# A change to a kernel

A Trainium2 kernel in Tile for eight cores. Each change is traced through the code before it is run; then its result is given, and at the end why.

## The inputs

From the reference program:

~~~python
kernel_name = 'mk_prb_d1_jaxref_r8_7a5701'
~~~

The reference program's inputs, by name, type and shape, before any split over the cores:

~~~text
L0_attn_x: bfloat16 [16, 512, 128]
L0_attn_Wqkv: bfloat16 [128, 384]
L0_attn_bqkv: bfloat16 [384]
L0_attn_Wout: bfloat16 [128, 128]
L0_attn_bout: bfloat16 [128]
L0_ffn_router_w1: bfloat16 [128, 128]
L0_ffn_router_w2: bfloat16 [128, 16]
L0_ffn_w1: bfloat16 [16, 128, 256]
L0_ffn_w2: bfloat16 [16, 128, 256]
L0_ffn_w3: bfloat16 [16, 256, 128]
~~~

## The kernel

This version passes the check below.

~~~python
from contextlib import ExitStack
import ml_dtypes
import numpy as np
import concourse.bass as bass
from concourse import mybir
BF = mybir.dt.bfloat16
F32 = mybir.dt.float32
F16 = mybir.dt.float16
U32 = mybir.dt.uint32
ACT = mybir.ActivationFunctionType
ALU = mybir.AluOpType
AX = mybir.AxisListType
PSUM = bass.MemoryType.PSUM
def input_shard_spec():
    return {"L0_attn_x": (("core_a", "core_b", "hbm"), None, None)}
def _rope_table():
    theta = 10000.0 ** (-np.arange(0, 8, 2, dtype=np.float32) / 8)
    freqs = np.arange(512, dtype=np.float32)[:, None] * theta[None, :]
    emb = np.concatenate([np.sin(freqs), np.cos(freqs)], axis=-1)
    both = np.stack([emb / np.sqrt(8.0), emb], axis=1).astype(np.float32)
    return np.ascontiguousarray(both.reshape(128, 4, 2, 8))
def kernel(tc, ins, outs):
    nc = tc.nc
    x, out = ins["L0_attn_x"], outs[0]
    wqkv, bqkv = ins["L0_attn_Wqkv"], ins["L0_attn_bqkv"]
    wout, bout = ins["L0_attn_Wout"], ins["L0_attn_bout"]
    rw1, rw2 = ins["L0_ffn_router_w1"], ins["L0_ffn_router_w2"]
    w1, w2, w3 = ins["L0_ffn_w1"], ins["L0_ffn_w2"], ins["L0_ffn_w3"]
    d_rope = nc.inline_tensor(_rope_table(), name="rope")
    d_id32 = nc.inline_tensor(np.eye(128, dtype=np.float32), name="id32")
    d_id16 = nc.inline_tensor(np.eye(128).astype(ml_dtypes.bfloat16), name="id16")
    d_iotap = nc.inline_tensor(
        (np.arange(128)[:, None] + 128 * np.arange(4)[None, :]).astype(np.float32), name="iotap")
    d_top = nc.dram_tensor("top_scratch", [2, 64, 32], F32)
    d_iota = nc.inline_tensor(
        np.broadcast_to(np.arange(512), (128, 512)).astype(np.float16).copy(), name="iota")
    d_topi = nc.dram_tensor("topi_scratch", [64, 32], F16)
    d_zero = nc.inline_tensor(np.zeros((128, 512), dtype=ml_dtypes.bfloat16), name="zeros")
    with ExitStack() as es:
        const = es.enter_context(tc.tile_pool(name="const", bufs=1))
        work = es.enter_context(tc.tile_pool(name="work", bufs=2))
        ps_s = es.enter_context(tc.tile_pool(name="ps_s", bufs=2, space=PSUM))
        ps_t = es.enter_context(tc.tile_pool(name="ps_t", bufs=3, space=PSUM))
        ps_v = es.enter_context(tc.tile_pool(name="ps_v", bufs=1, space=PSUM))
        man = es.enter_context(tc.manual_schedule(engines={
            mybir.EngineType.PE, mybir.EngineType.Activation, mybir.EngineType.DVE,
            mybir.EngineType.Pool, mybir.EngineType.SP}))
        x_sb = const.tile([128, 8, 128], BF, name="x_sb")
        xr = x[:, :, :].rearrange("b (p t) d -> p b t d", t=4)
        w_hi = const.tile([128, 384], BF, name="w_hi")
        bias = const.tile([128, 384], BF, name="bias")
        rope = const.tile([128, 4, 2, 8], F32, name="rope_sb")
        id32 = const.tile([128, 128], F32, name="id32_sb")
        id16 = const.tile([128, 128], BF, name="id16_sb")
        nc.vector.memset(bias[:], 0.0)
        nc.sync.dma_start(out=x_sb[:, 0:4, :], in_=xr[:, 0])
        nc.scalar.dma_start(out=w_hi[:], in_=wqkv[:, :])
        nc.scalar.dma_start(out=bias[0:1, :], in_=bqkv[:].unsqueeze(0))
        nc.sync.dma_start(out=id32[:], in_=d_id32[:, :])
        nc.scalar.dma_start(out=rope[:], in_=d_rope[:, :, :, :])
        nc.sync.dma_start(out=id16[:], in_=d_id16[:, :])
        nc.sync.dma_start(out=x_sb[:, 4:8, :], in_=xr[:, 1])
        rw1_b = const.tile([128, 128], BF, name="rw1_b")
        nc.sync.dma_start(out=rw1_b[:], in_=rw1[:, :])
        rw2_b = const.tile([128, 16], BF, name="rw2_b")
        nc.sync.dma_start(out=rw2_b[:], in_=rw2[:, :])
        iotap = const.tile([128, 4], F32, name="iotap_sb")
        nc.sync.dma_start(out=iotap[:], in_=d_iotap[:, :])
        wo_sb = const.tile([128, 128], BF, name="wo_sb")
        nc.sync.dma_start(out=wo_sb[:], in_=wout[:, :])
        bo_sb = const.tile([128, 128], BF, name="bo_sb")
        nc.sync.dma_start(out=bo_sb[:], in_=bout[:].partition_broadcast(128))
        iota = const.tile([128, 512], F16, name="iota_sb")
        nc.sync.dma_start(out=iota[:], in_=d_iota[:, :])
        kz = [const.tile([128, 4, 4, 512], BF, name=f"kz{b}") for b in range(2)]
        def kz_zero(b):
            nc.sync.dma_start(out=kz[b][:].rearrange("p a g k -> p (a g) k"),
                              in_=d_zero[:, :].unsqueeze(1).to_broadcast([128, 16, 512]))
        def kz_fill(b):
            for g in range(4):
                r = slice(32 * g, 32 * g + 32)
                nc.sync.dma_start(out=kz[b][r, :, g, :], in_=kT[b][r, :, :])
        kz_zero(0)
        w1_sb = const.tile([128, 16, 256], BF, name="w1_sb")
        w2_sb = const.tile([128, 16, 256], BF, name="w2_sb")
        w3_sb = const.tile([128, 16, 2, 128], BF, name="w3_sb")
        warm = const.tile([128, 384], BF, name="warm")
        nc.vector.memset(warm[:], 0.0)
        ones = const.tile([128, 128], BF, name="ones")
        nc.vector.memset(ones[:], 1.0)
        dumA = const.tile([128, 1], F32, name="dumA")
        eps = const.tile([128, 1], F32, name="eps")
        nc.vector.memset(eps[:], 1e-5)
        nc.scalar.activation(dumA[:], ones[:, 0:1], ACT.Sqrt)
        qaug = [const.tile([128, 4, 16, 32], BF, name=f"qaug{b}") for b in range(2)]
        kaug = [const.tile([128, 4, 16, 32], BF, name=f"kaug{b}") for b in range(2)]
        vaug = [const.tile([128, 4, 16, 32], BF, name=f"vaug{b}") for b in range(2)]
        def pads(b):
            nc.gpsimd.memset(qaug[b][:, :, :, 24:32], 0.0)
            nc.gpsimd.memset(kaug[b][:, :, :, 24:32], 1.0)
            nc.gpsimd.memset(vaug[b][:, :, :, 8:32], 1.0)
        pads(0)
        def warmup(n):
            pw = ps_v.tile([128, 512], F32, name="p_w", tag="v")
            for _ in range(n):
                nc.tensor.matmul(pw[:, 0:384], lhsT=warm[:, 0:128], rhs=warm[:, 0:384],
                                 start=True, stop=True)
        warmup(14)
        w_rot = const.tile([128, 256], BF, name="w_rot")
        def rotate(src, dst):
            s3 = src[:, 0:256].rearrange("p (h d) -> p h d", d=8)
            d3 = dst[:, 0:256].rearrange("p (h d) -> p h d", d=8)
            nc.gpsimd.tensor_scalar(d3[:, :, 0:4], s3[:, :, 1::2], -1.0, None, ALU.mult)
            nc.gpsimd.tensor_copy(d3[:, :, 4:8], s3[:, :, 0::2])
        rotate(w_hi, w_rot)
        rotate(bias[0:1, :], bias[32:33, :])
        stats = const.tile([128, 8, 6], F32, name="stats")
        mv = const.tile([128, 8, 2], F32, name="mv")
        rstd = const.tile([128, 8], F32, name="rstd")
        ve = const.tile([128, 8], F32, name="ve")
        mhalf = const.tile([128, 4], F32, name="mhalf")
        nc.vector.memset(mhalf[:], -0.5)
        xn = const.tile([128, 8, 128], F32, name="xn")
        xnb = const.tile([128, 8, 128], BF, name="xnb")
        xres = const.tile([128, 8, 128], F32, name="xres")
        def ln_stats(b):
            s = slice(4 * b, 4 * b + 4)
            for t in range(4 * b, 4 * b + 4):
                nc.vector.bn_stats(stats[:, t, :], x_sb[:, t, :])
            for t in range(4 * b, 4 * b + 4):
                nc.vector.bn_aggr(mv[:, t, :], stats[:, t, :])
        def ln_rstd(b):
            s = slice(4 * b, 4 * b + 4)
            if b == 0:
                nc.scalar.activation(ve[:, s], mv[:, s, 1], ACT.Sqrt, bias=eps[:])
                nc.vector.reciprocal(rstd[:, s], ve[:, s])
                nc.scalar.activation(dumA[:], ones[:, 0:1], ACT.Exp)
            else:
                nc.gpsimd.tensor_scalar(ve[:, s], mv[:, s, 1], 1e-5, None, ALU.add)
                nc.gpsimd.tensor_tensor(rstd[:, s], ve[:, s], mhalf[:], ALU.pow)
        def ln_apply(b, eng):
            for t in range(4 * b, 4 * b + 4):
                eng.tensor_scalar(xn[:, t, :], x_sb[:, t, :], mv[:, t, 0:1],
                                  rstd[:, t:t + 1], ALU.subtract, ALU.mult)
        xh = [const.tile([128, 512], BF, name=f"xh{b}") for b in range(2)]
        xl = [const.tile([128, 512], BF, name=f"xl{b}") for b in range(2)]
        qT = [const.tile([128, 4, 512], BF, name=f"qT{b}") for b in range(2)]
        kT = [const.tile([128, 4, 512], BF, name=f"kT{b}") for b in range(2)]
        def tps(name, shape=(128, 512), dt=F32):
            return ps_t.tile(list(shape), dt, name=name, tag="t")
        def sps(name):
            return ps_s.tile([128, 2, 512], F32, name=name, tag="s")
        def xpose_x(b):
            if b == 0:
                pp = [tps("p_xnT", (128, 256)) for _ in range(2)]
                for u in range(2):
                    p = pp[u]
                    for t in range(2):
                        nc.tensor.transpose(p[:, 128 * t:128 * t + 128], xn[:, 2 * u + t, :], id32[:])
                    s = slice(256 * u, 256 * u + 256)
                    nc.scalar.copy(xh[b][:, s], p[:])
                    nc.vector.tensor_tensor(xl[b][:, s], p[:], xh[b][:, s], ALU.subtract)
                warmup(3)
            else:
                p = tps("p_xnT")
                for t in range(4):
                    nc.tensor.transpose(p[:, 128 * t:128 * t + 128], xn[:, 4 + t, :], id32[:])
                xf = work.tile([128, 512], F32, name="xf", tag="f", bufs=5)
                nc.scalar.copy(xh[b][:], p[:])
                nc.scalar.copy(xf[:], p[:])
                nc.gpsimd.tensor_sub(xl[b][:], xf[:], xh[b][:])
        pq_of, tr_of = {}, {}
        def st_a(b, t):
            pq = sps("p_qkv")[:, 0, 0:384] if b == 0 else tps("p_qkv", (128, 384))[:]
            ts = slice(128 * t, 128 * t + 128)
            nc.tensor.matmul(pq, lhsT=ones[:], rhs=bias[:], start=True, stop=False)
            nc.tensor.matmul(pq, lhsT=xh[b][:, ts], rhs=w_hi[:], start=False, stop=False)
            nc.tensor.matmul(pq[:, 0:256], lhsT=xh[b][:, ts], rhs=w_rot[:], start=False, stop=False,
                             skip_group_check=True)
            nc.tensor.matmul(pq[:, 0:256], lhsT=xl[b][:, ts], rhs=w_rot[:], start=False, stop=False,
                             skip_group_check=True)
            nc.tensor.matmul(pq, lhsT=xl[b][:, ts], rhs=w_hi[:], start=False, stop=True)
            pq_of[b, t] = pq
        def st_b(b, t):
            pq = pq_of[b, t]
            tr = work.tile([128, 2, 16, 8], F32, name="trope", tag="trope")
            nc.vector.tensor_tensor(
                tr[:], pq[:, 0:256].rearrange("p (q h d) -> p q h d", q=2, d=8),
                rope[:, t, :, :].unsqueeze(2).to_broadcast([128, 2, 16, 8]), ALU.mult)
            vs = pq[:, 256:384].rearrange("p (h d) -> p h d", d=8)
            if b == 0:
                nc.scalar.copy(vaug[b][:, t, :, 0:8], vs)
            else:
                nc.vector.tensor_copy(vaug[b][:, t, :, 0:8], vs)
            tr_of[b, t] = tr
        def st_c(b, t):
            tr = tr_of[b, t]
            qa, ka = qaug[b][:, t], kaug[b][:, t]
            qd = qa[:, :, 0:16].rearrange("p n (r d) -> p n r d", d=8)
            qs = tr[:, 0].unsqueeze(2).to_broadcast([128, 16, 2, 8])
            kd = ka[:, :, 0:32].rearrange("p n (r d) -> p n r d", d=16)[:, :, :, 0:8]
            ks = tr[:, 1].unsqueeze(2).to_broadcast([128, 16, 2, 8])
            if b == 0:
                nc.vector.tensor_copy(kd, ks)
                nc.scalar.copy(qd, qs)
            else:
                nc.gpsimd.tensor_copy(kd, ks)
                nc.gpsimd.tensor_copy(qd, qs)
            nc.gpsimd.tensor_sub(ka[:, :, 8:16], tr[:, 1], ka[:, :, 0:8])
            nc.gpsimd.tensor_sub(qa[:, :, 16:24], tr[:, 0], qa[:, :, 0:8])
        def st_d(b, t, which):
            aug, dst = ((kaug[b], kT[b]), (qaug[b], qT[b]))[which]
            pt = tps("p_tr", (128, 4, 128), BF)
            for hg in range(4):
                nc.tensor.transpose(
                    pt[:, hg, :],
                    aug[:, t, 4 * hg:4 * hg + 4, :].rearrange("p n s -> p (n s)"), id16[:])
            d = dst[:, :, 128 * t:128 * t + 128]
            if b == 0 and which == 0:
                nc.vector.tensor_copy(d, pt[:])
            else:
                nc.scalar.copy(d, pt[:])
        blocks = [(b, qh, hg) for b in range(2) for qh in range(2) for hg in range(4)]
        pT_of, pv_of, oT_of, qm_of = {}, {}, {}, {}
        def smax(k, i, gp):
            b, qh, hg = blocks[k]
            qs = 256 * qh + 128 * i
            ps = sps("p_s")
            for j in range(2):
                r = slice(64 * gp + 32 * j, 64 * gp + 32 * j + 24)
                nc.tensor.matmul(ps[:, j, :], lhsT=qT[b][r, hg, qs:qs + 128],
                                 rhs=kT[b][r, hg, :], start=True, stop=True)
            h0 = 4 * hg + 2 * gp
            nc.vector.tensor_reduce(qaug[b][:, 2 * qh + i, h0:h0 + 2, 24], ps[:], AX.X, ALU.max,
                                    negate=True)
        def qmax(k):
            b, qh, hg = blocks[k]
            pm = tps("p_m", (128, 256), BF)
            for i in range(2):
                nc.tensor.transpose(
                    pm[:, 128 * i:128 * i + 128],
                    qaug[b][:, 2 * qh + i, 4 * hg:4 * hg + 4, :].rearrange("p n s -> p (n s)"), id16[:])
            qm_of[k] = work.tile([128, 256], BF, name="qm", tag="qm")
            nc.scalar.copy(qm_of[k][:], pm[:])
        attn = [const.tile([128, 4, 128], BF, name=f"attn{b}") for b in range(2)]
        def expo(k, kk, gp):
            b, qh, hg = blocks[k]
            if (kk, gp) == (0, 0):
                pT_of[k] = work.tile([128, 4, 4, 256], BF, name="pT", tag="pT")
            for g in (2 * gp, 2 * gp + 1):
                st = tps("p_st", (128, 2, 256))
                for j in range(2):
                    kt = 2 * kk + j
                    nc.tensor.matmul(st[:, j, :], lhsT=kz[b][:, hg, g, 128 * kt:128 * kt + 128],
                                     rhs=qm_of[k][:], start=True, stop=True)
                nc.scalar.activation(pT_of[k][:, g, 2 * kk:2 * kk + 2, :], st[:], ACT.Exp)
        def pvmm(k, kt):
            b, qh, hg = blocks[k]
            if kt == 0:
                pv_of[k] = ps_v.tile([128, 256], F32, name="p_pv", tag="v")
            for g in range(4):
                nc.tensor.matmul(pv_of[k][32 * g:32 * g + 32, :],
                                 lhsT=vaug[b][:, kt, 4 * hg + g, :],
                                 rhs=pT_of[k][:, g, kt, :], start=kt == 0, stop=kt == 3)
            if kt == 3:
                oT_of[k] = work.tile([128, 256], F32, name="oT", tag="oT")
                nc.scalar.copy(oT_of[k][:], pv_of[k][:])
        def onorm(k):
            b, qh, hg = blocks[k]
            po = tps("p_o", (128, 2, 4, 32))
            for i in range(2):
                nc.tensor.transpose(po[:, i].rearrange("p g s -> p (g s)"),
                                    oT_of[k][:, 128 * i:128 * i + 128], id32[:])
            rl = work.tile([128, 2, 4, 1], F32, name="rl", tag="rl")
            nc.vector.reciprocal(rl[:], po[:, :, :, 8:9])
            nc.vector.tensor_tensor(
                attn[b][:, 2 * qh:2 * qh + 2, 32 * hg:32 * hg + 32].rearrange(
                    "p i (g d) -> p i g d", d=8),
                po[:, :, :, 0:8], rl[:].to_broadcast([128, 2, 4, 8]), ALU.mult)
        NEG = -3.0e38
        logits = const.tile([64, 512], F32, name="logits")
        top = const.tile([64, 2, 32], F32, name="top")
        topi = const.tile([64, 32], F16, name="topi")
        sinfo = const.tile([128, 2, 8], F32, name="sinfo")
        irow = const.tile([128, 2, 512], F16, name="irow")
        sel = const.tile([128, 8, 512], BF, name="sel")
        selT = const.tile([128, 8, 512], BF, name="selT")
        xgT = const.tile([128, 2, 16, 32], BF, name="xgT")
        eo = const.tile([128, 8, 128], BF, name="eo")
        hT = const.tile([128, 16, 2, 2, 32], BF, name="hT")
        rw2_f = const.tile([128, 32], F32, name="rw2_f")
        hid = {}
        def router1(b):
            ph = tps("p_h")
            nc.tensor.matmul(ph[:], lhsT=rw1_b[:], rhs=xh[b][:], start=True, stop=False)
            nc.tensor.matmul(ph[:], lhsT=rw1_b[:], rhs=xl[b][:], start=False, stop=True)
            th = work.tile([128, 512], F32, name="th", tag="f", bufs=5)
            nc.scalar.activation(th[:], ph[:], ACT.Tanh, scale=0.5)
            hf = work.tile([128, 512], F32, name="xf", tag="f", bufs=5)
            nc.scalar.copy(hf[:], ph[:])
            hid[b] = work.tile([128, 512], F32, name="hid", tag="f", bufs=5)
            nc.gpsimd.tensor_mul(th[:], th[:], hf[:])
            nc.gpsimd.tensor_add(hid[b][:], th[:], hf[:])
        def router2():
            pl = tps("p_l", (64, 512))
            for b in range(2):
                nc.tensor.matmul(pl[32 * b:32 * b + 32, :], lhsT=rw2_f[:], rhs=hid[b][:],
                                 start=True, stop=True)
            nc.scalar.copy(logits[:], pl[:])
        idx = const.tile([64, 32], U32, name="idx")
        tv = const.tile([64, 32], F32, name="tv")
        nm = const.tile([64, 1], F32, name="nm")
        z = const.tile([64, 2], F32, name="z")
        ev = const.tile([64, 32], F32, name="ev")
        cur = {0: logits}
        def topk(r, part):
            s = slice(8 * r, 8 * r + 8)
            if part == 0:
                nc.vector.max(tv[:, s], cur[r][:])
                if r == 0:
                    nc.vector.tensor_scalar(nm[:], tv[:, 0:1], -1.0, None, ALU.mult)
                    junk = work.tile([64, 512], BF, name="junk", tag="junk", bufs=1)
                    nc.scalar.activation(junk[:], logits[:], ACT.Exp, bias=nm[:],
                                         accum_out=z[:, 0:1])
            elif part == 1:
                nc.vector.max_index(idx[:, s], tv[:, s], cur[r][:])
            else:
                cur[r + 1] = work.tile([64, 512], F32, name="lg", tag="f", bufs=5)
                nc.vector.match_replace(cur[r + 1][:], tv[:, s], cur[r][:], NEG)
        def topw():
            nc.scalar.activation(ev[:], tv[:], ACT.Exp, bias=nm[:], accum_out=z[:, 1:2])
            nc.gpsimd.tensor_copy(topi[:], idx[:])
            nc.gpsimd.tensor_copy(top[:, 0, :], idx[:])
            nc.sync.dma_start(out=d_topi[:, :], in_=topi[:])
            for b in range(2):
                nc.sync.dma_start(
                    out=irow[:, b, :],
                    in_=d_topi[32 * b:32 * b + 16, :].flatten().partition_broadcast(128))
        def topw2():
            den = work.tile([64, 2], F32, name="den", tag="den")
            nc.vector.scalar_tensor_tensor(den[:, 0:1], z[:, 0:1], 1e-9, z[:, 1:2],
                                           ALU.mult, ALU.add)
            nc.vector.reciprocal(den[:, 1:2], den[:, 0:1])
            nc.vector.tensor_scalar(top[:, 1, :], ev[:], den[:, 1:2], 0.5, ALU.mult, ALU.mult)
            nc.sync.dma_start(out=d_top[:, :, :].rearrange("c p s -> p c s"), in_=top[:])
            for b in range(2):
                for c in range(2):
                    nc.sync.dma_start(
                        out=sinfo[:, c, 4 * b:4 * b + 4],
                        in_=d_top[c, 32 * b:32 * b + 16, :].flatten().rearrange("(j p) -> p j", p=128),
                        allow_slow_non_contiguous=True)
        def mk_selT(b):
            for t in range(4):
                nc.gpsimd.tensor_scalar(selT[:, 4 * b + t, :], irow[:, b, :],
                                        iotap[:, t:t + 1], None, ALU.is_equal)
        def mk_sel(j):
            nc.gpsimd.tensor_scalar(sel[:, j, :], iota[:], sinfo[:, 0, j:j + 1], None,
                                    ALU.is_equal)
        def dispatch(b):
            px = tps("p_xg")
            for t in range(4):
                nc.tensor.matmul(px[:], lhsT=xnb[:, 4 * b + t, :], rhs=selT[:, 4 * b + t, :],
                                 start=t == 0, stop=t == 3)
            nc.scalar.copy(xgT[:, b].rearrange("p e s -> p (e s)"), px[:])
        def ffn_in(e2):
            pg = tps("p_g", (128, 2, 2, 2, 64))
            for e in range(2):
                for c in range(2):
                    for wi, w in enumerate((w1_sb, w2_sb)):
                        nc.tensor.matmul(
                            pg[:, wi, e, c, :].rearrange("p (b s) -> p b s", b=2),
                            lhsT=w[:, 2 * e2 + e, 128 * c:128 * c + 128],
                            rhs=xgT[:, :, 2 * e2 + e, :], start=True, stop=True)
            th = work.tile([128, 256], F32, name="fth", tag="fth")
            nc.scalar.activation(th[:], pg[:, 0].rearrange("p e c n -> p (e c n)"), ACT.Tanh, scale=0.5)
            gv = work.tile([128, 2, 256], F32, name="fgv", tag="fgv")
            nc.scalar.copy(gv[:], pg[:].rearrange("p w e c n -> p w (e c n)"))
            m = work.tile([128, 2, 256], F32, name="fm", tag="fm", bufs=1)
            nc.gpsimd.tensor_mul(m[:, 0], gv[:, 0], gv[:, 1])
            nc.gpsimd.tensor_mul(m[:, 1], m[:, 0], th[:])
            nc.gpsimd.tensor_add(hT[:, 2 * e2:2 * e2 + 2].rearrange("p e c b s -> p (e c b s)"),
                                 m[:, 0], m[:, 1])
        def ffn_out(j0):
            pe = tps("p_eo", (128, 2, 128))
            for jj in range(2):
                b, e4 = (j0 + jj) // 4, (j0 + jj) % 4
                for c in range(2):
                    for el in range(4):
                        e = 4 * e4 + el
                        nc.tensor.matmul(pe[32 * el:32 * el + 32, jj, :], lhsT=hT[:, e, c, b, :],
                                         rhs=w3_sb[:, e, c, :], start=c == 0, stop=c == 1)
            for jj in range(2):
                j = j0 + jj
                nc.scalar.activation(eo[:, j, :], pe[:, jj], ACT.Copy, scale=sinfo[:, 1, j:j + 1])
        units = [(b, qh) for b in range(2) for qh in range(2)]
        y = {u: const.tile([128, 256], BF, name=f"y{u[0]}{u[1]}") for u in units}
        every = {u: const.tile([128, 8, 256], BF, name=f"every{u[0]}{u[1]}") for u in units}
        aT_of, cc_of = {}, {}
        def open_cc():
            cc_of[0] = es.enter_context(tc.collective(
                replica_groups=[list(range(8))], shared_outs=[every[u][:] for u in units], sems=4))
        def final_a(u):
            b, qh = u
            pa = tps("p_at", (128, 256), BF)
            for i in range(2):
                nc.tensor.transpose(pa[:, 128 * i:128 * i + 128], attn[b][:, 2 * qh + i, :], id16[:])
            aT_of[u] = work.tile([128, 256], BF, name="aT", tag="aT", bufs=1)
            nc.scalar.copy(aT_of[u][:], pa[:])
        def final_b(u):
            b, qh = u
            pf = tps("p_f", (128, 2, 128))
            for i in range(2):
                q0 = 256 * qh + 128 * i
                for j in range(4):
                    nc.tensor.matmul(pf[:, i, :], lhsT=sel[:, 4 * b + j, q0:q0 + 128],
                                     rhs=eo[:, 4 * b + j, :], start=j == 0, stop=False)
                nc.tensor.matmul(pf[:, i, :], lhsT=aT_of[u][:, 128 * i:128 * i + 128],
                                 rhs=wo_sb[:], start=False, stop=True)
            t0 = 4 * b + 2 * qh
            nc.vector.tensor_tensor(y[u][:].rearrange("p (i d) -> p i d", i=2), pf[:],
                                    xres[:, t0:t0 + 2, :], ALU.add)
            cc, n = cc_of[0], 2 * b + qh
            inc = cc.remote_dma_broadcast_einops(every[u][:], y[u][:], remote_sem=cc.sems[n],
                                                 repeat="R p f -> S p R f")
            cc.wait_inc(cc.sems[n], inc, acquire=[every[u][:]])
            nc.sync.dma_start(
                out=out[:, :, :].rearrange("(r b) (p t) d -> b p r (t d)", b=2, t=4)[
                    b, :, :, 256 * qh:256 * qh + 256],
                in_=every[u][:])
        pads(1)
        ln_stats(0)
        ln_rstd(0)
        ln_apply(0, nc.vector)
        ln_stats(1)
        ln_rstd(1)
        xpose_x(0)
        for t in range(7):
            if t < 4:
                st_a(0, t)
            if 1 <= t < 5:
                st_b(0, t - 1)
                st_c(0, t - 1)
            if 2 <= t < 6:
                st_d(0, t - 2, 0)
                st_d(0, t - 2, 1)
        kz_fill(0)
        for q in range(2):
            s = slice(8 * q, 8 * q + 8)
            nc.sync.dma_start(out=w1_sb[:, s, :], in_=w1[s, :, :].rearrange("e d f -> d e f"))
            nc.sync.dma_start(out=w2_sb[:, s, :], in_=w2[s, :, :].rearrange("e d f -> d e f"))
            nc.sync.dma_start(out=w3_sb[:, s, :, :],
                              in_=w3[s, :, :].rearrange("e (c f) d -> f e c d", f=128))
        kz_zero(1)
        def rw2_prep():
            nc.gpsimd.memset(rw2_f[:], 0.0)
            nc.gpsimd.tensor_scalar(rw2_f[:, 0:16], rw2_b[:], 0.5, 0.0, ALU.mult, ALU.add)
        def late_pool():
            for t in range(8):
                nc.gpsimd.tensor_copy(xnb[:, t, :], xn[:, t, :])
            for t in range(8):
                nc.gpsimd.tensor_add(xres[:, t, :], x_sb[:, t, :], bo_sb[:])
        LAG = 3
        extra = {}
        def at(step, fn, *args):
            extra.setdefault(step, []).append(lambda: fn(*args))
        at(0, rw2_prep)
        at(0, ln_apply, 1, nc.gpsimd)
        at(1, router1, 0)
        at(5, xpose_x, 1)
        at(8, router1, 1)
        at(12, router2)
        for t in range(4):
            at(10 + 3 * t, st_a, 1, t)
            at(10 + 3 * t, st_b, 1, t)
            at(10 + 3 * t, st_c, 1, t)
            at(13 + 3 * t, st_d, 1, t, 0)
            at(14 + 3 * t, st_d, 1, t, 1)
        at(25, kz_fill, 1)
        at(20, open_cc)
        at(22, late_pool)
        s = 13
        for r in range(4):
            for part in range(3 if r < 3 else 2):
                at(s, topk, r, part)
                s += 1
        at(s, topw)
        at(s + 1, topw2)
        at(s + 2, mk_selT, 0)
        at(s + 2, mk_selT, 1)
        at(37, dispatch, 0)
        at(39, dispatch, 1)
        for e2 in range(8):
            at(41 + int(1.5 * e2), ffn_in, e2)
        for j in range(8):
            at(50 + j, mk_sel, j)
        for j in range(4):
            at(56 + j, ffn_out, 2 * j)
        at(60, final_a, (0, 0))
        at(61, final_b, (0, 0))
        at(62, final_a, (0, 1))
        at(63, final_b, (0, 1))
        BASE = 4 + LAG
        at(4 * 11 + BASE + 8, final_a, (1, 0))
        at(4 * 11 + BASE + 9, final_b, (1, 0))
        for k in range(16):
            at(4 * k + 5, qmax, k)
            for kt in range(4):
                at(4 * k + BASE + 2 + kt, pvmm, k, kt)
            at(4 * k + BASE + 6, onorm, k)
        at(4 * 15 + BASE + 7, final_a, (1, 1))
        at(4 * 15 + BASE + 8, final_b, (1, 1))
        for d in range(64 + BASE + 8):
            if d < 64:
                smax(d // 4, (d % 4) // 2, d % 2)
            e = d - BASE
            if 0 <= e < 64:
                expo(e // 4, (e % 4) // 2, e % 2)
            for fn in extra.get(d, ()):
                fn()
~~~

## The check

Each version is built for the chip and then run in the instruction-level simulator with its race detector on. The run must end, and the outputs must be finite and agree with the reference within bounds. A version can fail by a data race, a semaphore race, a deadlock, NaN or inf, wrong values, a read of memory that it has not written, or a refusal by the build. The simulator fills memory that was never written with NaN and refuses most reads of bytes that still belong to an earlier tile. Tile gives a tile its slot at its first write; tiles of one tag take their slots in the order in which the code first writes them, while other ready work may be reordered; a deadlock over slots is found when the kernel is built. The race detector takes semaphore waits and drains, with what follows from them, as order. Queue order serves between TensorE's matmuls and transposes, except in the row-tile case below; on another engine it does not order a compute instruction's write after an earlier compute instruction's read, whatever the distance. It also counts as data races, when nothing orders them, two engines on one PSUM bank and 32-partition quadrant, reads included; two matmuls from different row tiles of one tiling mode into one bank and quadrant; and two Pool instructions in which different Q7 cores both read or both write the same 16 partitions, the cores being counted from each operand's start partition. A wait on an engine's compute instruction covers its earlier compute instructions. Most reads of SBUF or PSUM bytes last written under another tensor's name are refused, padding included.

## Change 1, to the kernel above

~~~diff
--- before.py
+++ after.py
@@ -263,14 +263,14 @@
                                  lhsT=vaug[b][:, kt, 4 * hg + g, :],
                                  rhs=pT_of[k][:, g, kt, :], start=kt == 0, stop=kt == 3)
             if kt == 3:
-                oT_of[k] = work.tile([128, 256], F32, name="oT", tag="oT")
+                oT_of[k] = work.tile([128, 256], BF, name="oT", tag="oT")
                 nc.scalar.copy(oT_of[k][:], pv_of[k][:])
         def onorm(k):
             b, qh, hg = blocks[k]
-            po = tps("p_o", (128, 2, 4, 32))
+            po = tps("p_o", (128, 2, 4, 32), BF)
             for i in range(2):
                 nc.tensor.transpose(po[:, i].rearrange("p g s -> p (g s)"),
-                                    oT_of[k][:, 128 * i:128 * i + 128], id32[:])
+                                    oT_of[k][:, 128 * i:128 * i + 128], id16[:])
             rl = work.tile([128, 2, 4, 1], F32, name="rl", tag="rl")
             nc.vector.reciprocal(rl[:], po[:, :, :, 8:9])
             nc.vector.tensor_tensor(
@@ -460,60 +460,65 @@
             for t in range(8):
                 nc.gpsimd.tensor_add(xres[:, t, :], x_sb[:, t, :], bo_sb[:])
         LAG = 3
-        extra = {}
+        extra, extra_col = {}, {}
         def at(step, fn, *args):
             extra.setdefault(step, []).append(lambda: fn(*args))
+        def col(step, fn, *args):
+            extra_col.setdefault(step, []).append(lambda: fn(*args))
         at(0, rw2_prep)
         at(0, ln_apply, 1, nc.gpsimd)
         at(1, router1, 0)
-        at(5, xpose_x, 1)
-        at(8, router1, 1)
-        at(12, router2)
+        at(3, xpose_x, 1)
+        at(4, router1, 1)
+        col(6, router2)
         for t in range(4):
-            at(10 + 3 * t, st_a, 1, t)
-            at(10 + 3 * t, st_b, 1, t)
-            at(10 + 3 * t, st_c, 1, t)
-            at(13 + 3 * t, st_d, 1, t, 0)
-            at(14 + 3 * t, st_d, 1, t, 1)
-        at(25, kz_fill, 1)
-        at(20, open_cc)
-        at(22, late_pool)
-        s = 13
+            at(5 + 2 * t, st_a, 1, t)
+            at(5 + 2 * t, st_b, 1, t)
+            at(5 + 2 * t, st_c, 1, t)
+            at(7 + 2 * t, st_d, 1, t, 0)
+            at(7 + 2 * t, st_d, 1, t, 1)
+        at(14, kz_fill, 1)
+        at(10, open_cc)
+        at(11, late_pool)
+        s = 14
         for r in range(4):
             for part in range(3 if r < 3 else 2):
-                at(s, topk, r, part)
+                at(s // 2, topk, r, part)
                 s += 1
-        at(s, topw)
-        at(s + 1, topw2)
-        at(s + 2, mk_selT, 0)
-        at(s + 2, mk_selT, 1)
-        at(37, dispatch, 0)
-        at(39, dispatch, 1)
+        at(s // 2, topw)
+        at((s + 1) // 2, topw2)
+        at((s + 1) // 2, mk_selT, 0)
+        at((s + 1) // 2, mk_selT, 1)
+        at(18, dispatch, 0)
+        at(19, dispatch, 1)
         for e2 in range(8):
-            at(41 + int(1.5 * e2), ffn_in, e2)
+            at(20 + (3 * e2) // 4, ffn_in, e2)
         for j in range(8):
-            at(50 + j, mk_sel, j)
+            at(25 + j // 2, mk_sel, j)
         for j in range(4):
-            at(56 + j, ffn_out, 2 * j)
-        at(60, final_a, (0, 0))
-        at(61, final_b, (0, 0))
-        at(62, final_a, (0, 1))
-        at(63, final_b, (0, 1))
-        BASE = 4 + LAG
-        at(4 * 11 + BASE + 8, final_a, (1, 0))
-        at(4 * 11 + BASE + 9, final_b, (1, 0))
+            col(28 + j // 2, ffn_out, 2 * j)
+        at(30, final_a, (0, 0))
+        at(30, final_b, (0, 0))
+        at(31, final_a, (0, 1))
+        at(31, final_b, (0, 1))
         for k in range(16):
-            at(4 * k + 5, qmax, k)
+            at(2 * k + 2, qmax, k)
             for kt in range(4):
-                at(4 * k + BASE + 2 + kt, pvmm, k, kt)
-            at(4 * k + BASE + 6, onorm, k)
-        at(4 * 15 + BASE + 7, final_a, (1, 1))
-        at(4 * 15 + BASE + 8, final_b, (1, 1))
-        for d in range(64 + BASE + 8):
-            if d < 64:
-                smax(d // 4, (d % 4) // 2, d % 2)
-            e = d - BASE
-            if 0 <= e < 64:
-                expo(e // 4, (e % 4) // 2, e % 2)
+                col(2 * k + LAG + 1 + kt // 2, pvmm, k, kt)
+            at(2 * k + LAG + 3, onorm, k)
+        at(32, final_a, (1, 0))
+        at(32, final_b, (1, 0))
+        at(2 * 15 + LAG + 3, final_a, (1, 1))
+        at(2 * 15 + LAG + 3, final_b, (1, 1))
+        for d in range(32 + LAG + 5):
+            if d < 32:
+                smax(d // 2, d % 2, 0)
+                smax(d // 2, d % 2, 1)
+            e = d - LAG
+            if 0 <= e < 32:
+                expo(e // 2, e % 2, 0)
+                expo(e // 2, e % 2, 1)
             for fn in extra.get(d, ()):
                 fn()
+            for fn in extra_col.get(d, ()):
+                fn()
~~~

### Trace

1. The diff in order.
 - `oT` becomes BF (tag "oT"). `po` becomes BF (PSUM tag "t"), and its transposes use `id16`.
 - A second list, `extra_col`, is added with `col`; it is run after `extra` in each step.
 - Batch-1 preparation, the router, top-k, the selection tables, dispatch, ffn and the finals move to earlier steps; `open_cc` moves to 10.
 - The main loop shrinks to 40 steps, each with two `smax` and two `expo` calls; `BASE` goes and `LAG` = 3 is used directly.

2. Is the BF transpose legal? `oT` is [128, 256] BF, `id16` is BF, and `po` is (128, 2, 4, 32) BF, 512 B of one bank. The Trainium skill says a transpose writes its input dtype uncast, and that 2-byte elements go out in pairs, each landing in place when runs are even and 4-byte aligned. Each output is 128 contiguous elements starting at byte 0 or 256, so the pairs are aligned. Input, identity and output agree in dtype.

3. Who reads `po`? DVE does: `nc.vector.reciprocal(rl[:], po[:, :, :, 8:9])` and a `tensor_tensor` with `rl` in F32 and output in BF `attn`. PSUM reads of any dtype are allowed at element alignment; element 8 is byte 16. Only one input is in PSUM. All 32 columns per head are written, since `vaug` columns 8:32 are ones, so nothing unwritten is read.

4. Does the rounding hurt? Numerator and denominator each get about 2^-9 relative error, and the quotient was already stored in BF `attn`. The sum is of the same order as the rounding already there, and it passes through `wo_sb` into a BF `y` beside the residual. It is a small loss; the exact bound is not printed.

5. Block pipeline, k = 0. `smax(0,0,·)` runs at d=0 and `smax(0,1,·)` at d=1. `qmax(0)` is at 2, `expo` kk=0 at 3 and kk=1 at 4. `col(2 * k + LAG + 1 + kt // 2, ...)` gives kt 0,1 at 4 and kt 2,3 at 5; `onorm` is at 6. Does kt=2 read `pT` before kk=1 writes it? The write is at 4 and the read at 5. The `pT` allocation at (kk, gp) = (0, 0) is still first.

6. k = 7: smax 14,15, qmax 16, expo 17,18, pvmm 18,19, onorm 20. k = 15: smax 30,31, qmax 32, expo 33,34, pvmm 34,35, onorm 36. `range(32 + LAG + 5)` reaches 39, so every registered step runs.

7. Slots of the pipeline.
 - "v" has one slot: `p_pv` k is opened at 2k+4 and copied out at 2k+5, and k+1 opens at 2k+6.
 - "pT" has two: k's last read is at 2k+5, and k+2 is first written at 2k+7.
 - "qm" has two: k is read until 2k+4, and k+2 is written at 2k+6.
 - "oT" is written at 2k+5 and read at 2k+6.
 None needs a release that stands later in the code than its reuse.

8. PSUM tag "t" (three slots): each tile is written and emptied within its function, and the batch-1 `p_qkv` within the adjoining `st_a`, `st_b`. Tag "s": each `p_s` is reduced at once, and two calls per step merely alternate the two slots. The two row tiles of `smax` write `ps[:, j, :]`, 512 F32 each, so separate banks. A reused slot waits on the DVE reduce, which itself waited on the earlier matmuls, so row tiles do not meet.

9. Batch-1 preparation. `ln_apply(1)` at 0 writes `xn`; `xpose_x(1)` at 3; `router1(1)` at 4; `st_a/b/c(1,t)` at 5, 7, 9, 11; `st_d` at 7, 9, 11, 13. At step 7 the list holds `st_d(1,0)` before `st_a(1,1)`, by registration order. Is `qT[1]`, `kT[1]` ready for k = 8? First `smax` is at 16. `kz_fill(1)` at 14 reads `kT[1]` complete at 13, after `kz_zero(1)`; the first reader, `expo(8)`, is at 19. `smax(8)` writes `qaug[1]` column 24 only after the `st_d` transposes at 13.

10. Router. `router2` is in the column list of 6, with `hid[0]` from 1, `hid[1]` from 4 and `rw2_f` from 0. Top-k uses s = 14..24 halved: 7,7,8 / 8,9,9 / 10,10,11 / 11,12. The parts keep their order. `topw` is 25//2 = 12, registered after `topk(3,1)`; `topw2` and `mk_selT` are at 13, registered in that order. `logits` (6) precedes the first `max` (7).

11. Tag "f", five slots, order: th0, hf0, hid0, xf1, th1, hf1, hid1, lg1, lg2, lg3, as before. hf1 and hid1 take slots whose readers are in `router1(0)`. lg1 in turn can take hid0's, whose last read is in `router2` at 6, before `match_replace` at 8. lg2 and lg3 follow xf1 and th1, both done by 4. Does any wait point forward? None does.

12. Could SP or Pool stall in a ring? SP order is topi store, irow loads (12), top store, sinfo loads (13), `kz_fill(1)` (14). Pool order is `late_pool` (11), topi copies (12), `mk_selT` (13). `mk_selT` waits on irow, which waits on the earlier Pool copy; the sinfo path waits on DVE and ACT work from 7 to 13. Dependencies go backward in code order throughout. The DRAM scratch stores and loads keep their order inside `topw` and `topw2`.

13. FFN. `dispatch` at 18, 19 reads `xnb` (11) and `selT` (13). `ffn_in` is at 20,20,21,22,23,23,24,25; `mk_sel` at 25..28; `ffn_out` in the column list of 28,28,29,29, after all `hT`. `ffn_out` writes four column quadrants at K=128, one row tile, so moving it beside `pvmm` adds no bank conflict.

14. Finals. (0,0) at 30 and (0,1) at 31 need `eo` (29), `sel` (28), `xres` (11) and `onorm(7)` (20). (1,0) at 32 needs `onorm(11)` at 28. (1,1) at 36 shares its step with `onorm(15)`: that is registered in the k loop, before the final calls, so it runs first. "aT" has one slot, and every `final_a` is now followed directly by its `final_b`.

15. `open_cc` at 10 precedes the first `cc_of[0]` use at 30. Sems are still indexed `2 * b + qh`, one per unit and used once, so different increments cannot satisfy one wait. Shared outs are untouched before the broadcasts. SBUF shrinks by 1 KiB.

16. Weighing: the riskiest new access is `final_a((1, 1))` reading `attn[1]` in the same step as `onorm(15)`, closed by `at(2 * k + LAG + 3, onorm, k)` being registered earlier. Next is the BF `po`, closed by matching dtypes and aligned pairs. What remains is the unprinted tolerance against a small extra rounding. The forecast is a pass.

Verdict before the run: it passes the check (chance of passing: 88 in 100).

### Result

The version passed the check.

## Why change 1 passed

A near version deadlocked:

~~~text
concourse.bass_interp.DeadlockException: Deadlock detected!
Tile aT_1917 (needed by I-1918, InstTensorCopy from kernel.py::408) is waiting for a slot of tag 'aT' (without tag= or offset=, a tile's tag is its name) of pool 'work' (bufs=1); all of that tag's slots are held by aT_1840.
If the tiles on a line above must be live at the same time, raise bufs= for their tag or give some of them another tag.
Core 0, ins I-1924, InstMatmult from kernel.py::417 deadlocked waiting for instruction I-1918, InstTensorCopy from kernel.py::408 to complete in instruction I-1924
[cut]
~~~

From that version to this one:

~~~diff
--- before.py
+++ after.py
@@ -507,6 +507,6 @@
                 col(2 * k + LAG + 1 + kt // 2, pvmm, k, kt)
             at(2 * k + LAG + 3, onorm, k)
-        at(2 * 11 + LAG + 4, final_a, (1, 0))
-        at(2 * 11 + LAG + 5, final_b, (1, 0))
+        at(32, final_a, (1, 0))
+        at(32, final_b, (1, 0))
         at(2 * 15 + LAG + 3, final_a, (1, 1))
         at(2 * 15 + LAG + 3, final_b, (1, 1))
~~~

The place most easily broken is tag "aT", given one slot by `bufs=1`. `final_a` fills it with a ScalarE copy, and the last matmuls of the matching `final_b` free it. In this version each pair stands together: (0,0) at 30, (0,1) at 31, (1,0) at `at(32, ...)`, (1,1) at 36. TensorE therefore meets a tile's readers before anything that waits for the next tile.

The near version had `final_a` of (1,0) at 2·11+3+4 = 29 and its `final_b` at 30. Step 30 runs in registration order: `final_a` (0,0), `final_b` (0,0), then `final_b` (1,0). The copy for (0,0) needs the slot that (1,0) holds. The (0,0) matmul waits for that copy, and the matmuls that would free the slot stand behind it on TensorE. The message fits: aT_1917 waits while aT_1840 holds the slot, and I-1924, an InstMatmult, waits for I-1918. That these are (0,0) and (1,0) is likely, from the code order.

The kernel before the change also split (1,0), at 59 and 60, with `final_a` (0,0) at 60. There `final_b` (0,0) came only at 61, after `final_b` (1,0), so the wait resolved. The deciding rule, slots by first write, comes from the check's text, and the holder of the slot from the message; that the waits stand in code order on TensorE comes from `tc.manual_schedule`, which lists that engine in this kernel.

On a chip. No chip run of this version is shown, and a pass in the simulator leaves that open.

The trace in hindsight. Step 14 decided it: "aT" has one slot and every `final_a` is followed directly by its `final_b`, which holds at 30, 31, 32 and 36. Step 16 ranks `onorm(15)` before `final_a((1, 1))` as the riskiest place, and that order does hold at 36. The near run shows that the one-slot order was the tighter point.

The recounts agree: top-k at 7 to 12, `ffn_in` at 20 to 25, `onorm(11)` at 28, 1 KiB saved on `oT`. Step 4 left the tolerance open because the bound is not printed; the pass settles it for these inputs in the simulator.

To carry over. When a schedule is compressed and a tag has one slot, list the fills and last reads of that tag in per-engine code order, registration order within a step included. Check that no later tile's consumer stands ahead of the earlier tile's last reader on the same engine.
